# Two-step lag for the high/low split of rotated q/k tiles in the projection stage

A Trainium2 kernel in raw Bass, reviewed for correctness before it was run.

## The reference

~~~python
import numpy as np
import jax
import jax.numpy as jnp
def _softmax(x, axis=-1):
    return jax.nn.softmax(x, axis=axis)
def _gelu(x):
    return jax.nn.gelu(x, approximate=True)
def _silu(x):
    return jax.nn.silu(x)
def _sigmoid(x):
    return jax.nn.sigmoid(x)
def _layernorm(x, axis=-1, eps=1e-05):
    m = jnp.mean(x, axis=axis, keepdims=True)
    v = jnp.var(x, axis=axis, keepdims=True)
    return (x - m) / jnp.sqrt(v + eps)
def _scatter_add(tgt, idx, src, axis=0):
    return tgt.at[idx].add(src)
def _segment_sum(src, seg, n):
    return jax.ops.segment_sum(src, seg, n)
kernel_name = 'mk_seq_postln_d1_jaxref_r4_ab91af'
def setup_inputs(seed: int=0):
    np.random.seed(seed)
    _w = jnp.asarray
    def _L0_attn_setup():
        import jax, jax.numpy as jnp
        import numpy as np
        H, HKV, HD = (16, 4, 128)
        def _rope(x, cos, sin):
            xr = x.reshape(*x.shape[:-1], HD // 2, 2)
            a, b = (xr[..., 0], xr[..., 1])
            c = cos[None, :, None, :]
            s = sin[None, :, None, :]
            return jnp.stack([a * c - b * s, a * s + b * c], axis=-1).reshape(x.shape)
        key = jax.random.key(seed)
        ks = jax.random.split(key, 5)
        B, T, C = (2, 512, 512)
        std = 0.02
        return {'x': jax.random.normal(ks[0], (B, T, C), jnp.float32), 'Wq': jax.random.normal(ks[1], (C, H * HD), jnp.float32) * std, 'bq': jnp.zeros((H * HD,), jnp.float32), 'Wk': jax.random.normal(ks[2], (C, HKV * HD), jnp.float32) * std, 'bk': jnp.zeros((HKV * HD,), jnp.float32), 'Wv': jax.random.normal(ks[3], (C, HKV * HD), jnp.float32) * std, 'bv': jnp.zeros((HKV * HD,), jnp.float32), 'Wo': jax.random.normal(ks[4], (H * HD, C), jnp.float32) * std, 'bo': jnp.zeros((C,), jnp.float32)}
    _L0_attn_in = _L0_attn_setup()
    def _L0_ffn_setup():
        import jax, jax.numpy as jnp
        import numpy as np
        TOP_K = 8
        CAPACITY = 256
        key = jax.random.key(seed)
        k1, k2, k3, k4 = jax.random.split(key, 4)
        B, S, H, E, I = (2, 256, 512, 64, 192)
        hidden_states = jax.random.normal(k1, (B, S, H), dtype=jnp.float32)
        router_weight = jax.random.normal(k2, (E, H), dtype=jnp.float32) * 0.02
        gate_up_proj = jax.random.normal(k3, (E, H, 2 * I), dtype=jnp.float32) * 0.02
        down_proj = jax.random.normal(k4, (E, I, H), dtype=jnp.float32) * 0.02
        return {'hidden_states': hidden_states, 'router_weight': router_weight, 'gate_up_proj': gate_up_proj, 'down_proj': down_proj}
    _L0_ffn_in = _L0_ffn_setup()
    _d = {'L0_attn_x': _L0_attn_in['x'], 'L0_attn_Wq': _L0_attn_in['Wq'], 'L0_attn_bq': _L0_attn_in['bq'], 'L0_attn_Wk': _L0_attn_in['Wk'], 'L0_attn_bk': _L0_attn_in['bk'], 'L0_attn_Wv': _L0_attn_in['Wv'], 'L0_attn_bv': _L0_attn_in['bv'], 'L0_attn_Wo': _L0_attn_in['Wo'], 'L0_attn_bo': _L0_attn_in['bo'], 'L0_ffn_router_weight': _L0_ffn_in['router_weight'], 'L0_ffn_gate_up_proj': _L0_ffn_in['gate_up_proj'], 'L0_ffn_down_proj': _L0_ffn_in['down_proj']}
    _x0 = _d['L0_attn_x']
    _d['L0_attn_x'] = jax.random.normal(jax.random.fold_in(jax.random.key(seed), 1), (1, 2048, 512), dtype=_x0.dtype)
    del _x0
    return _d
def reference(L0_attn_x, L0_attn_Wq, L0_attn_bq, L0_attn_Wk, L0_attn_bk, L0_attn_Wv, L0_attn_bv, L0_attn_Wo, L0_attn_bo, L0_ffn_router_weight, L0_ffn_gate_up_proj, L0_ffn_down_proj):
    def _L0_attn_ref(x, Wq, bq, Wk, bk, Wv, bv, Wo, bo):
        import jax, jax.numpy as jnp
        import numpy as np
        H, HKV, HD = (16, 4, 128)
        def _rope(x, cos, sin):
            xr = x.reshape(*x.shape[:-1], HD // 2, 2)
            a, b = (xr[..., 0], xr[..., 1])
            c = cos[None, :, None, :]
            s = sin[None, :, None, :]
            return jnp.stack([a * c - b * s, a * s + b * c], axis=-1).reshape(x.shape)
        B, T, C = x.shape
        G = H // HKV
        q = (x @ Wq + bq).reshape(B, T, H, HD)
        k = (x @ Wk + bk).reshape(B, T, HKV, HD)
        v = (x @ Wv + bv).reshape(B, T, HKV, HD)
        theta = 1.0 / 10000.0 ** (jnp.arange(0, HD, 2, dtype=jnp.float32) / HD)
        freqs = jnp.arange(T, dtype=jnp.float32)[:, None] * theta[None, :]
        cos, sin = (jnp.cos(freqs), jnp.sin(freqs))
        q = _rope(q, cos, sin)
        k = _rope(k, cos, sin)
        q = q.transpose(0, 2, 1, 3).reshape(B, G, HKV, T, HD)
        k = k.transpose(0, 2, 1, 3)
        v = v.transpose(0, 2, 1, 3)
        scale = 1.0 / np.sqrt(H).astype(np.float32)
        scores = jnp.einsum('bgjtd,bjsd->bgjts', q, k) * scale
        mask = jnp.tril(jnp.ones((T, T), dtype=bool))
        scores = jnp.where(mask[None, None, None], scores, -jnp.inf)
        wei = jax.nn.softmax(scores, axis=-1)
        out = jnp.einsum('bgjts,bjsd->bgjtd', wei, v)
        out = out.transpose(0, 3, 1, 2, 4).reshape(B, T, H * HD)
        return out @ Wo + bo
    def _L0_ffn_ref(hidden_states, router_weight, gate_up_proj, down_proj):
        import jax, jax.numpy as jnp
        import numpy as np
        TOP_K = 8
        CAPACITY = 256
        B, S, H = hidden_states.shape
        E = router_weight.shape[0]
        K, C = (TOP_K, CAPACITY)
        x = hidden_states.reshape(-1, H)
        logits = x @ router_weight.T
        probs = jax.nn.softmax(logits, axis=-1)
        topw, topi = jax.lax.top_k(probs, K)
        topw = topw / jnp.sum(topw, axis=-1, keepdims=True)
        flat_e = topi.reshape(-1)
        oh = jax.nn.one_hot(flat_e, E, dtype=jnp.int32)
        pos = jnp.take_along_axis(jnp.cumsum(oh, axis=0), flat_e[:, None], axis=1)[:, 0] - 1
        x_rep = jnp.repeat(x, K, axis=0)
        xe = jnp.zeros((E, C, H), x.dtype).at[flat_e, pos].set(x_rep, mode='drop')
        gu = jnp.einsum('ech,ehf->ecf', xe, gate_up_proj)
        g, u = jnp.split(gu, 2, axis=-1)
        h = jax.nn.silu(g) * u
        ye = jnp.einsum('eci,eih->ech', h, down_proj)
        valid = pos < C
        y_flat = jnp.where(valid[:, None], ye[flat_e, jnp.minimum(pos, C - 1)], 0.0)
        y = jnp.sum(y_flat.reshape(-1, K, H) * topw.reshape(-1, K)[..., None], axis=1)
        return y.reshape(B, S, H)
    x = L0_attn_x
    x = _layernorm(x + _L0_attn_ref(x, L0_attn_Wq, L0_attn_bq, L0_attn_Wk, L0_attn_bk, L0_attn_Wv, L0_attn_bv, L0_attn_Wo, L0_attn_bo), axis=-1)
    x = _layernorm(x + _L0_ffn_ref(x, L0_ffn_router_weight, L0_ffn_gate_up_proj, L0_ffn_down_proj), axis=-1)
    return x
_drawn_inputs = setup_inputs
def setup_inputs(seed=0):
    import zlib
    import numpy as np
    out = dict(_drawn_inputs(seed))
    spreads = {'L0_attn_bq': (0.0, 0.8),
     'L0_attn_bk': (0.0, 0.8),
     'L0_attn_bv': (0.0, 0.1),
     'L0_attn_bo': (0.0, 0.1)}
    factors = {'L0_attn_Wq': 3.572,
     'L0_attn_Wk': 3.514,
     'L0_ffn_router_weight': 5.471,
     'L0_ffn_gate_up_proj': 4.936,
     'L0_ffn_down_proj': 4.934}
    for name, (base, spread) in spreads.items():
        noise = np.random.default_rng([zlib.crc32(name.encode()), seed]).standard_normal(out[name].shape)
        drawn = base * np.exp(spread * noise) if base else spread * noise
        out[name] = jnp.asarray(drawn.astype(out[name].dtype))
    for name, factor in factors.items():
        out[name] = (out[name] * factor).astype(out[name].dtype)
    return out
~~~

## The kernel before

This version passed the check below.

Parts that the change does not touch are left out, as marked.

~~~python
from contextlib import ExitStack
import numpy as np
import concourse.bass as bass
from concourse import mybir
F32 = mybir.dt.float32
F32R = mybir.dt.float32r
BF16 = mybir.dt.bfloat16
I32 = mybir.dt.int32
U32 = mybir.dt.uint32
ALU = mybir.AluOpType
ACT = mybir.ActivationFunctionType
AX_X = mybir.AxisListType.X
P = 128
T = 2048
C = 512
H, HKV, HD = 16, 4, 128
G = H // HKV
E, TOPK, CAP = 64, 8, 256
I = 192
IT = I - P
NB = T // P
NC = C // P
NT = T // 512
EPS = 1e-5
MASKED = -1.0e30
HI, LO = 0, 1
SLOTS = E * CAP
CH = CAP // P
WO_EARLY = 12
def loop(eng, n, body):
    body(0, True)
    with eng.Fori(1, n) as i:
        body(i, False)
def wait_alone(eng, passed, sem, value):
    eng.wait_ge(sem, value)
    eng.sem_inc(passed, 1)
def split3(a, b):
    return ((a[LO], b[HI]), (a[HI], b[LO]), (a[HI], b[HI]))
def stage_project(nc, passed, x, wqk, wv, bv, cos, sin, ident_d, qk_d, v_d):
    NH = H + HKV
    with ExitStack() as ctx:
        def sb(name, shape, dt=F32):
            return ctx.enter_context(nc.sbuf_tensor("p1_" + name, shape, dt))
        def ps(name, shape):
            return ctx.enter_context(nc.psum_tensor("p1_" + name, shape, F32))
        def sem(name):
            return ctx.enter_context(nc.semaphore("p1_" + name))
        ident = sb("ident", [P, P])
        xraw = [sb(f"xraw{k}", [P, C]) for k in range(2)]
        xt = [[sb(f"xt{k}{s}", [P, NC, P], F32R) for s in "hl"] for k in range(2)]
        xT = [sb(f"xT{s}", [P, NC, T], F32R) for s in "hl"]
        wv_raw = sb("wv_raw", [P, NC * C])
        wv_s = [sb(f"wv{s}", [P, NC * C], F32R) for s in "hl"]
        bv_b = sb("bv_b", [P, C])
        vfull = [sb(f"vfull{k}", [P, C]) for k in range(2)]
        vout = [sb(f"vout{k}", [P, HKV, 2, HD], F32R) for k in range(2)]
        cosT, sinT = sb("cosT", [P, T]), sb("sinT", [P, T])
        w_raw = [sb(f"w_raw{k}", [P, NC * P + 1]) for k in range(2)]
        bias = [sb(f"bias{k}", [P, 1]) for k in range(2)]
        w_s = [[sb(f"w{k}{s}", [P, NC * P], F32R) for s in "hl"] for k in range(2)]
        qb = [sb(f"qb{k}", [P, 512]) for k in range(2)]
        sw = [sb(f"sw{k}", [P, 512]) for k in range(2)]
        rc = [sb(f"rc{k}", [P, 512]) for k in range(2)]
        rs = [sb(f"rs{k}", [P, 512]) for k in range(2)]
        qr = [sb(f"qr{k}", [P, 512]) for k in range(NT)]
        qout = [sb(f"qout{k}", [P, NT, 2, 512], F32R) for k in range(2)]
        pt = [ps(f"pt{k}", [P, NC, P]) for k in range(2)]
        pv = [ps(f"pv{k}", [P, C]) for k in range(2)]
        pq = [ps(f"pq{k}", [P, 512]) for k in range(NT)]
        x_in = [sem(f"x_in{k}") for k in range(2)]
        ident_in, const_in, wv_in = sem("ident_in"), sem("const_in"), sem("wv_in")
        wv_hi, wv_lo = sem("wv_hi"), sem("wv_lo")
        xt_done, xt_hi, xt_lo = sem("xt_done"), sem("xt_hi"), sem("xt_lo")
        hi_kept, lo_kept = sem("hi_kept"), sem("lo_kept")
        v_mm, v_full, v_hi, v_lo = sem("v_mm"), sem("v_full"), sem("v_hi"), sem("v_lo")
        v_out = [sem(f"v_out{k}") for k in range(2)]
        w_in = [sem(f"w_in{k}") for k in range(2)]
        w_hi, w_lo = sem("w_hi"), sem("w_lo")
        q_mm, q_swap, q_prod = sem("q_mm"), sem("q_swap"), sem("q_prod")
        q_rot, q_hi, q_lo = sem("q_rot"), sem("q_hi"), sem("q_lo")
        q_out = [sem(f"q_out{k}") for k in range(2)]
        block = ctx.enter_context(nc.Block())
        @block.sync
        def _(sp):
            sp.dma_start(ident[:], ident_d).then_inc(ident_in, 16)
            for k in range(2):
                sp.dma_start(xraw[k][:], x[k * P:(k + 1) * P, :]).then_inc(x_in[k], 16)
            sp.dma_start(wv_raw[:], wv).then_inc(wv_in, 16)
            sp.dma_start(bv_b[:], bv.partition_broadcast(P)).then_inc(wv_in, 16)
            def load_x(tb, k):
                sp.wait_ge(xt_done, tb - 1)
                sp.dma_start(xraw[k][:], x[bass.ds(tb * P, P), :]).then_inc(x_in[k], 16)
            def store_v(tb, k):
                sp.wait_ge(v_lo, tb + 1)
                sp.dma_start(v_d[bass.ds(tb, 1)].rearrange("o j p h d -> p (o j) h d"),
                             vout[k][:].bitcast(F32)).then_inc(v_out[k], 16)
            for k in range(2):
                load_x(2 + k, k)
            for k in range(2):
                sp.dma_start(w_raw[k][:], wqk[k]).then_inc(w_in[k], 16)
            sp.dma_start(cosT[:], cos).then_inc(const_in, 16)
            sp.dma_start(sinT[:], sin).then_inc(const_in, 16)
            with sp.Fori(2, NB // 2) as i:
                for k in range(2):
                    load_x(i * 2 + k, k)
                    store_v(i * 2 + (k - 4), k)
            for tb in range(NB - 4, NB):
                store_v(tb, tb % 2)
            def head_step(i, first, last=False):
                for k in range(2):
                    n = i * 2 + k
                    if not last:
                        sp.wait_ge(w_lo, n + 1)
                        sp.dma_start(w_raw[k][:], wqk[bass.ds(n + 2, 1)].rearrange("o p m -> (o p) m")
                                     ).then_inc(w_in[k], 16)
                    for t in range(NT):
                        sp.wait_ge(q_lo, n * NT + (t + 1))
                        sp.dma_start(qk_d[bass.ds(n, 1), :, t].rearrange("o p h t -> (o p) h t"),
                                     qout[k][:, t].bitcast(F32)).then_inc(q_out[k], 16)
            with sp.Fori(0, NH // 2 - 1) as i:
                head_step(i, False)
            head_step(NH // 2 - 1, False, last=True)
            for k in range(2):
                sp.wait_ge(v_out[k], 16 * (NB // 2))
                sp.wait_ge(q_out[k], 16 * NT * (NH // 2))
        @block.tensor
        def _(pe):
            def transposes(tb, k, i, early):
                pe.wait_ge(x_in[k], i * 16 + 16)
                if not early:
                    pe.wait_ge(xt_lo, tb - 1)
                for c in range(NC):
                    last = nc.tensor.transpose(pt[k][:, c, :], xraw[k][:, c * P:(c + 1) * P], ident[:])
                last.then_inc(xt_done, 1)
            def project_v(tb, k, early):
                pe.wait_ge(xt_lo, tb + 1)
                if not early:
                    pe.wait_ge(v_full, tb - 1)
                for n, (a, b) in enumerate(split3(xt[k], wv_s)):
                    for c in range(NC):
                        last = nc.tensor.matmul(pv[k][:], a[:, c, :], b[:, c * C:(c + 1) * C],
                                                start=(n == 0 and c == 0), stop=(n == 2 and c == NC - 1))
                last.then_inc(v_mm, 1)
            pe.wait_ge(ident_in, 16)
            transposes(0, 0, 0, True)
            pe.wait_ge(wv_lo, 1)
            transposes(1, 1, 0, True)
            project_v(0, 0, True)
            transposes(2, 0, 1, False)
            project_v(1, 1, True)
            with pe.Fori(1, NB // 2 - 1) as i:
                transposes(i * 2 + 1, 1, i, False)
                project_v(i * 2, 0, False)
                transposes(i * 2 + 2, 0, i + 1, False)
                project_v(i * 2 + 1, 1, False)
            transposes(NB - 1, 1, NB // 2 - 1, False)
            project_v(NB - 2, 0, False)
            project_v(NB - 1, 1, False)
            pe.wait_ge(hi_kept, NB)
            pe.wait_ge(lo_kept, NB)
            def head_step(i, first):
                for k in range(2):
                    n = i * 2 + k
                    pe.wait_ge(w_lo, n + 1)
                    for t in range(NT):
                        if not (first and k == 0):
                            pe.wait_ge(q_swap, n * NT + t - NT + 1)
                        for m, (a, b) in enumerate(split3(w_s[k], xT)):
                            for c in range(NC):
                                last = nc.tensor.matmul(pq[t][:], a[:, c * P:(c + 1) * P],
                                                        b[:, c, t * 512:(t + 1) * 512],
                                                        start=(m == 0 and c == 0), stop=(m == 2 and c == NC - 1))
                        last.then_inc(q_mm, 1)
            loop(pe, NH // 2, head_step)
        @block.scalar
        def _(act):
            act.wait_ge(wv_in, 32)
            nc.scalar.copy(wv_s[HI][:], wv_raw[:]).then_inc(wv_hi, 1)
            def x_hi(tb, k, early):
                act.wait_ge(xt_done, tb + 1)
                if not early:
                    act.wait_ge(v_mm, tb - 1)
                    act.wait_ge(hi_kept, tb - 1)
                    act.wait_ge(lo_kept, tb - 1)
                nc.scalar.copy(xt[k][HI][:], pt[k][:]).then_inc(xt_hi, 1)
            def v_hi_part(tb, k, i, early):
                act.wait_ge(v_full, tb + 1)
                if not early:
                    act.wait_ge(v_out[k], i * 16)
                nc.scalar.copy(vout[k][:, :, HI, :], vfull[k][:].rearrange("p (j d) -> p j d", j=HKV)
                               ).then_inc(v_hi, 1)
            for k in range(2):
                x_hi(k, k, True)
            for k in range(2):
                x_hi(2 + k, k, False)
                v_hi_part(k, k, 0, True)
            with act.Fori(1, NB // 2 - 1) as i:
                for k in range(2):
                    x_hi(i * 2 + (2 + k), k, False)
                    v_hi_part(i * 2 + k, k, i, False)
            for k in range(2):
                v_hi_part(NB - 2 + k, k, NB // 2 - 1, False)
            def weights_hi(n, k, i, early):
                act.wait_ge(w_in[k], i * 16 + 16)
                if not early:
                    act.wait_ge(q_mm, n * NT - NT)
                nc.scalar.copy(bias[k][:], w_raw[k][:, NC * P:])
                nc.scalar.copy(w_s[k][HI][:], w_raw[k][:, 0:NC * P]).then_inc(w_hi, 1)
            def swap(q, n, k, t, early):
                act.wait_ge(q_mm, q + 1)
                if not early:
                    act.wait_ge(q_prod, q - 1)
                half = HD // 2
                if t == 0:
                    act.wait_ge(w_hi, n + 1)
                nc.scalar.activation(qb[t % 2][:], pq[t][:], ACT.Identity, bias=bias[k][:])
                nc.scalar.activation(sw[t % 2][0:half, :], pq[t][half:P, :], ACT.Identity, bias=bias[k][half:P])
                nc.scalar.activation(sw[t % 2][half:P, :], pq[t][0:half, :], ACT.Identity, bias=bias[k][0:half]
                                     ).then_inc(q_swap, 1)
            def q_hi_part(q, k, t, i, early):
                act.wait_ge(q_rot, q + 1)
                if t == 0 and not early:
                    act.wait_ge(q_out[k], i * (16 * NT))
                nc.scalar.copy(qout[k][:, t, HI, :], qr[t][:]).then_inc(q_hi, 1)
            weights_hi(0, 0, 0, True)
            def head_step(i, first, last=False):
                for k in range(2):
                    n = i * 2 + k
                    for t in range(NT):
                        q = i * (2 * NT) + (k * NT + t)
                        swap(q, n, k, t, first and k == 0 and t < 2)
                        if t > 0:
                            q_hi_part(q - 1, k, t - 1, i, first)
                        elif k > 0:
                            q_hi_part(q - 1, 0, NT - 1, i, first)
                        elif not first:
                            q_hi_part(q - 1, 1, NT - 1, i, False)
                        if t == 0 and not (last and k == 1):
                            weights_hi(n + 1, 1 - k, i + k, first and k == 0)
            head_step(0, True)
            with act.Fori(1, NH // 2 - 1) as i:
                head_step(i, False)
            head_step(NH // 2 - 1, False, last=True)
            q_hi_part(NH * NT - 1, 1, NT - 1, NH // 2 - 1, False)
        @block.vector
        def _(dve):
            dve.wait_ge(wv_hi, 1)
            nc.vector.tensor_tensor(wv_s[LO][:], wv_raw[:], wv_s[HI][:].bitcast(F32), ALU.subtract
                                    ).then_inc(wv_lo, 1)
            def x_lo(tb, k):
                dve.wait_ge(xt_hi, tb + 1)
                nc.vector.tensor_tensor(xt[k][LO][:], pt[k][:], xt[k][HI][:].bitcast(F32), ALU.subtract
                                        ).then_inc(xt_lo, 1)
            def keep_lo(tb, k):
                dve.wait_ge(xt_lo, tb + 1)
                nc.vector.tensor_copy(xT[LO][:, :, bass.ds(tb * P, P)], xt[k][LO][:].bitcast(F32)).then_inc(lo_kept, 1)
            def v_bias(tb, k, early):
                dve.wait_ge(v_mm, tb + 1)
                if not early:
                    dve.wait_ge(v_lo, tb - 1)
                nc.vector.tensor_tensor(vfull[k][:], pv[k][:], bv_b[:], ALU.add).then_inc(v_full, 1)
            def v_lo_part(tb, k):
                dve.wait_ge(v_hi, tb + 1)
                nc.vector.tensor_tensor(vout[k][:, :, LO, :], vfull[k][:].rearrange("p (j d) -> p j d", j=HKV),
                                        vout[k][:, :, HI, :].bitcast(F32), ALU.subtract).then_inc(v_lo, 1)
            for k in range(2):
                x_lo(k, k)
                keep_lo(k, k)
            def step(i, first):
                for k in range(2):
                    tb = i * 2 + k
                    x_lo(tb + 2, k)
                    v_bias(tb, k, first)
                    keep_lo(tb + 2, k)
                    v_lo_part(tb, k)
            step(0, True)
            with dve.Fori(1, NB // 2 - 1) as i:
                step(i, False)
            for k in range(2):
                v_bias(NB - 2 + k, k, False)
                v_lo_part(NB - 2 + k, k)
            def weights_lo(n, k):
                dve.wait_ge(w_hi, n + 1)
                nc.vector.tensor_tensor(w_s[k][LO][:], w_raw[k][:, 0:NC * P], w_s[k][HI][:].bitcast(F32), ALU.subtract
                                        ).then_inc(w_lo, 1)
            def q_products(q, t, early):
                dve.wait_ge(q_swap, q + 1)
                if not early:
                    dve.wait_ge(q_rot, q - 1)
                k, cols = t % 2, slice(t * 512, (t + 1) * 512)
                nc.vector.tensor_tensor(rc[k][:], qb[k][:], cosT[:, cols], ALU.mult)
                nc.vector.tensor_tensor(rs[k][:], sw[k][:], sinT[:, cols], ALU.mult).then_inc(q_prod, 1)
            def q_lo_part(q, k, t):
                dve.wait_ge(q_hi, q + 1)
                nc.vector.tensor_tensor(qout[k][:, t, LO, :], qr[t][:], qout[k][:, t, HI, :].bitcast(F32),
                                        ALU.subtract).then_inc(q_lo, 1)
            dve.wait_ge(const_in, 32)
            weights_lo(0, 0)
            def head_step(i, first, last=False):
                for k in range(2):
                    n = i * 2 + k
                    if not (last and k == 1):
                        weights_lo(n + 1, 1 - k)
                    for t in range(NT):
                        q_products(n * NT + t, t, first and k == 0 and t < 2)
                        if t > 0:
                            q_lo_part(n * NT + t - 1, k, t - 1)
                        elif k > 0:
                            q_lo_part(n * NT - 1, 0, NT - 1)
                        elif not first:
                            q_lo_part(n * NT - 1, 1, NT - 1)
            head_step(0, True)
            with dve.Fori(1, NH // 2 - 1) as i:
                head_step(i, False)
            head_step(NH // 2 - 1, False, last=True)
            q_lo_part(NH * NT - 1, 1, NT - 1)
        @block.gpsimd
        def _(pool):
            def keep_hi(i, first):
                for k in range(2):
                    wait_alone(pool, passed, xt_hi, i * 2 + (k + 1))
                    nc.gpsimd.tensor_copy(xT[HI][:, :, bass.ds((i * 2 + k) * P, P)], xt[k][HI][:].bitcast(F32)
                                          ).then_inc(hi_kept, 1)
            loop(pool, NB // 2, keep_hi)
            def sum_products(i, first):
                for k in range(2):
                    for t in range(NT):
                        q = i * (2 * NT) + (k * NT + t)
                        pool.wait_ge(q_prod, q + 1)
                        if not (first and k == 0):
                            pool.wait_ge(q_lo, q - (NT - 1))
                        nc.gpsimd.tensor_tensor(qr[t][:], rc[t % 2][:], rs[t % 2][:], ALU.add).then_inc(q_rot, 1)
            loop(pool, NH // 2, sum_products)
def stage_attend(nc, passed, ident_d, mask_d, qk_d, v_d, o_d, wo, wo_raw, wo_in):
    U = NB * G
    blk = lambda u: u // G
    width = lambda u: (blk(u) + 1) * P
    ngrp = lambda u: 1 if width(u) <= 1024 else 2
    ntr = lambda u: -(-(blk(u) + 1) // 4)
    SG = [0]
    TG = [0]
    for u in range(U):
        SG.append(SG[-1] + ngrp(u))
        TG.append(TG[-1] + ntr(u))
    PAIRS = U // 2
    KEEP = 5
    LAG = 3
    WEIGH = LAG + 2
    OUT = WEIGH + 2
    def score_group(u, a):
        return (u % 2) if ngrp(u) == 1 else a
    before, last_use = {}, {}
    for u in [u - U for u in range(U)] + list(range(U)):
        for a in range(ngrp(u % U)):
            s = score_group(u % U, a)
            before[(u, a)] = last_use.get(s)
            last_use[s] = SG[u % U] + a - (SG[U] if u < 0 else 0)
    with ExitStack() as ctx:
        def sb(name, shape, dt=F32):
            return ctx.enter_context(nc.sbuf_tensor("p2_" + name, shape, dt))
        def ps(name, shape):
            return ctx.enter_context(nc.psum_tensor("p2_" + name, shape, F32))
        def sem(name):
            return ctx.enter_context(nc.semaphore("p2_" + name))
        ident = sb("ident", [P, P])
        identb = sb("identb", [P, P], BF16)
        maskb = sb("maskb", [P, P], BF16)
        maskf = sb("maskf", [P, P])
        kT = sb("kT", [P, NT, 2, 512], F32R)
        v = sb("v", [P, NB, 2, HD], F32R)
        k_next = sb("k_next", [P, 2, 512], F32R)
        v_next = sb("v_next", [P, 4, 2, HD], F32R)
        q = [sb(f"q{k}", [P, G, 2, 512], F32R) for k in range(2)]
        prob = [sb(f"prob{k}", [P, T]) for k in range(KEEP)]
        pT = [[sb(f"pT{k}{s}", [P, NB, 2, P], F32R) for s in "hl"] for k in range(2)]
        oT = [sb(f"oT{k}", [P, 2, 2, P], F32R) for k in range(2)]
        nmax, nmax1 = sb("nmax", [P, KEEP]), sb("nmax1", [P, KEEP])
        nm = sb("nm", [P, KEEP])
        rsum = sb("rsum", [P, KEEP, 2])
        part = sb("part", [P, KEEP])
        den = sb("den", [P, KEEP])
        inv = sb("inv", [P, KEEP])
        S = ps("S", [P, 2, 1024])
        TP = [ps(f"TP{k}", [P, 4, P]) for k in range(2)]
        O = [ps(f"O{k}", [P, 2, P]) for k in range(2)]
        const_in, const_ready = sem("const_in"), sem("const_ready")
        next_in, k_first, v_first, v_free = sem("next_in"), sem("k_first"), sem("v_first"), sem("v_free")
        k_in = [None] + [sem(f"k_in{c}") for c in range(1, NT)]
        v_in = [None] + [sem(f"v_in{c}") for c in range(1, NT)]
        q_in = [sem(f"q_in{k}") for k in range(2)]
        scored, max_part, max_ready, exped = sem("scored"), sem("max_part"), sem("max_ready"), sem("exped")
        den_ready, inv_ready, normed = sem("den_ready"), sem("inv_ready"), sem("normed")
        turned, turn_hi, turn_lo = sem("turned"), sem("turn_hi"), sem("turn_lo")
        weighed, o_hi, o_lo = sem("weighed"), sem("o_hi"), sem("o_lo")
        o_out = [sem(f"o_out{k}") for k in range(2)]
        FREE = 2
        block = ctx.enter_context(nc.Block())
        def load_q(sp, j, tc):
            sp.dma_start(q[tc % 2][:].bitcast(F32), qk_d[bass.ds(j * G, G), :, tc]
                         .rearrange("g p h t -> p g h t")).then_inc(q_in[tc % 2], 16)
        def load_next(sp, j):
            sp.dma_start(k_next[:].bitcast(F32), qk_d[bass.ds(j + H, 1), :, 0].rearrange("o p h t -> (o p) h t")
                         ).then_inc(next_in, 16)
            sp.dma_start(v_next[:].bitcast(F32), v_d[0:4, bass.ds(j, 1)].rearrange("b o p h d -> (o p) b h d")
                         ).then_inc(next_in, 16)
        def load_k(sp, j):
            for c in range(1, NT):
                sp.dma_start(kT[:, c].bitcast(F32), qk_d[bass.ds(j + H, 1), :, c].rearrange("o p h t -> (o p) h t")
                             ).then_inc(k_in[c], 16)
        def load_v(sp, j):
            for c in range(1, NT):
                sp.dma_start(v[:, c * 4:(c + 1) * 4, :, :].bitcast(F32), v_d[c * 4:(c + 1) * 4, bass.ds(j, 1)]
                             .rearrange("b o p h d -> (o p) b h d")).then_inc(v_in[c], 16)
        def lagged(i, lag, first):
            u = i - lag
            return (u, 0) if u >= 0 else None if first else (u + U, 1)
        def steps(eng, step, tail):
            def body(j, first):
                for i in range(U):
                    step(j, i, first)
            loop(eng, HKV, body)
            for i in range(U, U + tail + 1):
                step(HKV - 1, i, False)
        @block.sync
        def _(sp):
            sp.dma_start(ident[:], ident_d).then_inc(const_in, 16)
            sp.dma_start(maskf[:], mask_d).then_inc(const_in, 16)
            load_next(sp, 0)
            load_q(sp, 0, 0)
            def store(j, p):
                b, g = blk(2 * p), 2 * p % G
                sp.wait_ge(o_lo, j * PAIRS + (p + 1 + FREE))
                sp.dma_start(o_d[b, :, bass.ds(j, 1), g:g + 2].rearrange("p o g h t -> p (o g) h t"),
                             oT[p % 2][:].bitcast(F32)).then_inc(o_out[p % 2], 16)
            def head(j, first=False, last=False):
                if not first:
                    sp.wait_ge(scored, j * SG[U])
                load_k(sp, j)
                load_q(sp, j, 1)
                if not first:
                    store(j - 1, PAIRS - 2)
                    sp.wait_ge(weighed, j * PAIRS + FREE)
                load_v(sp, j)
                if not first:
                    store(j - 1, PAIRS - 1)
                for p in range(PAIRS - 2):
                    store(j, p)
                    if p == 5 and not last:
                        sp.wait_ge(k_first, j + 1)
                        sp.wait_ge(v_first, j + 1)
                        load_next(sp, j + 1)
                    if p in (6, 14, 22):
                        tc = p // 8
                        sp.wait_ge(scored, j * SG[U] + SG[16 * tc + 16])
                        if tc < 2:
                            load_q(sp, j, tc + 2)
                        elif not last:
                            load_q(sp, j + 1, 0)
            head(0, first=True)
            with sp.Fori(1, HKV - 1) as j:
                head(j)
            sp.dma_start(wo_raw[:], wo[:, 0:WO_EARLY, :]).then_inc(wo_in, 16)
            head(HKV - 1, last=True)
            for p in (PAIRS - 2, PAIRS - 1):
                store(HKV - 1, p)
            for k in range(2):
                sp.wait_ge(o_out[k], HKV * (8 * PAIRS))
        @block.tensor
        def _(pe):
            def scores(j, u, a, first):
                b, g, tc = blk(u), u % G, u // 16
                if u == 0:
                    pe.wait_ge(k_first, j + 1)
                elif u % 16 == 0 and a == 0:
                    pe.wait_ge(k_in[tc], j * 16 + 16)
                if u % 16 == 0 and a == 0:
                    pe.wait_ge(q_in[tc % 2], j * 32 + (16 + 16 * (tc // 2)))
                qs = [q[tc % 2][:, g, s, (b % 4) * P:(b % 4 + 1) * P] for s in (HI, LO)]
                if not (first and before[(u, a)] < 0):
                    pe.wait_ge(exped, j * SG[U] + (before[(u, a)] + 1))
                s = score_group(u, a)
                for c0 in range(a * 1024, min(width(u), a * 1024 + 1024), 512):
                    w = min(512, width(u) - c0)
                    out = S[:, s, c0 - a * 1024:c0 - a * 1024 + w]
                    for n, (x, y) in enumerate(split3(qs, [kT[:, c0 // 512, s2, 0:w] for s2 in (HI, LO)])):
                        mm = nc.tensor.matmul(out, x, y, start=(n == 0), stop=(n == 2))
                    if c0 + w == width(u):
                        mm = nc.tensor.matmul(S[:, s, width(u) - P - a * 1024:width(u) - a * 1024], identb[:],
                                              maskb[:], start=False, stop=True, skip_group_check=True)
                mm.then_inc(scored, 1)
            def turn(j, back, u, t):
                if t % 2 == 0:
                    pe.wait_ge(normed, j * SG[U] + (SG[u] + t // 2 + 1 - back * SG[U]))
                n = TG[u] + t
                pe.wait_ge(turn_lo, j * TG[U] + (n + 1 - back * TG[U]))
                for s in range(4 * t, min(4 * t + 4, blk(u) + 1)):
                    mm = nc.tensor.transpose(TP[n % 2][:, s % 4, :], prob[u % KEEP][:, s * P:(s + 1) * P], ident[:])
                mm.then_inc(turned, 1)
            def weigh(j, back, p, part):
                nb = blk(2 * p) + 1
                cut = (nb + 1) // 2
                if part == 0:
                    if p == 0:
                        pe.wait_ge(v_first, j + 1)
                    elif p % 8 == 0:
                        pe.wait_ge(v_in[p // 8], j * 16 + 16)
                    pe.wait_ge(turn_lo, j * TG[U] + (TG[2 * p + 2] + FREE - back * TG[U]))
                    pe.wait_ge(o_lo, j * PAIRS + (p + 1 - back * PAIRS))
                for s in (range(cut), range(cut, nb))[part]:
                    for n, (x, y) in enumerate(split3([v[:, s, h, :] for h in (HI, LO)],
                                                      [pT[p % 2][h][:, s, :, :] for h in (HI, LO)])):
                        mm = nc.tensor.matmul(O[p % 2][:], x, y, start=(s == 0 and n == 0),
                                              stop=(s == nb - 1 and n == 2))
                        if s == nb - 1 and n == 2:
                            mm.then_inc(weighed, 1)
                        elif p == PAIRS - 1 and s == cut - 1 and n == 2:
# ... lines 517 to 645 left out
def stage_route(nc, passed, x, wo, bo, rw, ident_d, lower_d, o_d, x1_d, slot_d, comb, wcomb, wo_raw, wo_in):
    with ExitStack() as ctx:
        def sb(name, shape, dt=F32):
            return ctx.enter_context(nc.sbuf_tensor("p3_" + name, shape, dt))
        def ps(name, shape):
            return ctx.enter_context(nc.psum_tensor("p3_" + name, shape, F32))
        def sem(name):
            return ctx.enter_context(nc.semaphore("p3_" + name))
        PARTS = 4
# ... lines 655 to 732 left out
        def _(pe):
            PART = H // PARTS
# ... lines 735 to 918 left out
def stage_experts(nc, passed, gu, dn, ident_d, slot_d, x1_d, y_d):
    PAIRS = E // 2
    GU = 3 * P
    with ExitStack() as ctx:
        def sb(name, shape, dt=F32):
            return ctx.enter_context(nc.sbuf_tensor("p4_" + name, shape, dt))
        def ps(name, shape):
            return ctx.enter_context(nc.psum_tensor("p4_" + name, shape, F32))
        def sem(name):
            return ctx.enter_context(nc.semaphore("p4_" + name))
        WCOLS = NC * GU + C
# ... lines 930 to 961 left out
        GUC, DNC = slice(0, NC * GU), slice(NC * GU, WCOLS)
# ... lines 963 to 1214 left out
def stage_combine(nc, passed, x1_d, y_d, comb, wcomb, out):
    with ExitStack() as ctx:
        def sb(name, shape, dt=F32):
            return ctx.enter_context(nc.sbuf_tensor("p5_" + name, shape, dt))
        def sem(name):
            return ctx.enter_context(nc.semaphore("p5_" + name))
# ... lines 1221 to 1267 left out
        def _(dve):
            nc.vector.memset(eps[:], EPS).then_inc(eps_ready, 1)
            STEPS = TOPK + 1
# ... lines 1271 to 1305 left out
def build(nc, x, wqk, wv, bv, cos, sin, ident, mask, lower, wo, bo, rw, gu, dn, out):
    qk_d = nc.dram_tensor("qk_scratch", [H + HKV, HD, NT, 2, 512], F32, kind="Internal").ap()
    v_d = nc.dram_tensor("v_scratch", [NB, HKV, P, 2, HD], F32, kind="Internal").ap()
    o_d = nc.dram_tensor("o_scratch", [NB, HD, HKV, G, 2, P], F32, kind="Internal").ap()
    x1_d = nc.dram_tensor("x1_scratch", [T, C], F32, kind="Internal").ap()
    slot_d = nc.dram_tensor("slot_scratch", [SLOTS, 1], I32, kind="Internal").ap()
    y_d = nc.dram_tensor("y_scratch", [SLOTS, C], F32, kind="Internal").ap()
    with ExitStack() as ctx:
        comb = ctx.enter_context(nc.sbuf_tensor("comb", [P, NB, TOPK], F32))
        wcomb = ctx.enter_context(nc.sbuf_tensor("wcomb", [P, NB, TOPK], F32))
        passed = ctx.enter_context(nc.semaphore("passed"))
        stage_project(nc, passed, x, wqk, wv, bv, cos, sin, ident, qk_d, v_d)
        with nc.sbuf_tensor("wo_raw", [P, WO_EARLY, C], F32) as wo_raw, nc.semaphore("wo_in") as wo_in:
# ... lines 1319 to 1351 left out
_ORDER = ["x", "wqk", "wv", "bv", "cos", "sin", "ident", "mask", "lower", "wo", "bo", "rw", "gu", "dn"]
_INS = ["L0_attn_x", "L0_attn_Wq", "L0_attn_bq", "L0_attn_Wk", "L0_attn_bk", "L0_attn_Wv", "L0_attn_bv", "L0_attn_Wo",
        "L0_attn_bo", "L0_ffn_router_weight", "L0_ffn_gate_up_proj", "L0_ffn_down_proj"]
def kernel(**inputs):
# ... lines 1356 to 1360 left out
    for name in _ORDER:
        a = np.ascontiguousarray(arrays[name])
        feed[f"in_{name}"] = a
        args.append(nc.dram_tensor(f"in_{name}", a.shape, mybir.dt.from_np(a.dtype), kind="ExternalInput").ap())
    out = nc.dram_tensor("out", [T, C], F32, kind="ExternalOutput").ap()
# ... lines 1366 to 1369 left out
~~~

## The change

In the q/k projection, the Scalar engine rounds each rotated tile to its high part and the Vector engine subtracts to get the low part. The change runs both splits two tiles behind the current one instead of one. The round trip through Scalar, Vector and GpSimd then has a full extra step to finish before either engine waits for its result. Two tail calls replace one at the end, so that the last two tiles are still split and stored.

~~~diff
--- before.py
+++ after.py
@@ -228,21 +228,22 @@
                     n = i * 2 + k
                     for t in range(NT):
                         q = i * (2 * NT) + (k * NT + t)
                         swap(q, n, k, t, first and k == 0 and t < 2)
-                        if t > 0:
-                            q_hi_part(q - 1, k, t - 1, i, first)
+                        if t >= 2:
+                            q_hi_part(q - 2, k, t - 2, i, first)
                         elif k > 0:
-                            q_hi_part(q - 1, 0, NT - 1, i, first)
+                            q_hi_part(q - 2, 0, t + NT - 2, i, first)
                         elif not first:
-                            q_hi_part(q - 1, 1, NT - 1, i, False)
+                            q_hi_part(q - 2, 1, t + NT - 2, i, False)
                         if t == 0 and not (last and k == 1):
                             weights_hi(n + 1, 1 - k, i + k, first and k == 0)
             head_step(0, True)
             with act.Fori(1, NH // 2 - 1) as i:
                 head_step(i, False)
             head_step(NH // 2 - 1, False, last=True)
-            q_hi_part(NH * NT - 1, 1, NT - 1, NH // 2 - 1, False)
+            for t in (NT - 2, NT - 1):
+                q_hi_part(NH * NT - NT + t, 1, t, NH // 2 - 1, False)
         @block.vector
         def _(dve):
             dve.wait_ge(wv_hi, 1)
             nc.vector.tensor_tensor(wv_s[LO][:], wv_raw[:], wv_s[HI][:].bitcast(F32), ALU.subtract
@@ -302,19 +303,20 @@
                     if not (last and k == 1):
                         weights_lo(n + 1, 1 - k)
                     for t in range(NT):
                         q_products(n * NT + t, t, first and k == 0 and t < 2)
-                        if t > 0:
-                            q_lo_part(n * NT + t - 1, k, t - 1)
+                        if t >= 2:
+                            q_lo_part(n * NT + (t - 2), k, t - 2)
                         elif k > 0:
-                            q_lo_part(n * NT - 1, 0, NT - 1)
+                            q_lo_part(n * NT + (t - 2), 0, t + NT - 2)
                         elif not first:
-                            q_lo_part(n * NT - 1, 1, NT - 1)
+                            q_lo_part(n * NT + (t - 2), 1, t + NT - 2)
             head_step(0, True)
             with dve.Fori(1, NH // 2 - 1) as i:
                 head_step(i, False)
             head_step(NH // 2 - 1, False, last=True)
-            q_lo_part(NH * NT - 1, 1, NT - 1)
+            for t in (NT - 2, NT - 1):
+                q_lo_part(NH * NT - NT + t, 1, t)
         @block.gpsimd
         def _(pool):
             def keep_hi(i, first):
                 for k in range(2):
~~~

## The check

The check is the build for the chip, then a run in the instruction-level simulator with its race detector on. The run must end, and the outputs must be finite and agree with the reference within bounds. The ways it can end:

A. it passes
B. a data race: two accesses to the same memory (SBUF, PSUM or DRAM) that nothing orders, a PSUM bank conflict among them
C. a semaphore race: a wait that different increments can meet, or an increment or clear that is not ordered with a wait and can change what the wait sees
D. deadlock or hang: instructions wait on each other for ever, whether the build finds the cycle, the simulator stops, or the run times out
E. NaN or inf turns up in an output or on the way
F. wrong values: finite, but they differ from the reference by more than the check allows
G. a read of memory that was never written or still holds another tile's data, or an access out of bounds
H. the build refuses the kernel: no space, an operand or instruction that the hardware rules do not allow, or a check of the builder such as low-precision accumulation
I. the chip stops the program with an error

## The review, before the run

Let q = n*NT + t, with NT = 4 and 80 tiles in all.

**Indices and counts.** For `t >= 2` the split takes tile t-2 of the same head. For t = 0 and 1 it takes tiles 2 and 3 of the previous head through `t + NT - 2`. In the first trip with k = 0 and t < 2 nothing is split. The tails cover tiles 78 and 79. Scalar and Vector therefore each make 80 splits in tile order, and `q_hi` and `q_lo` both end at 80. The final `q_out` wait of 640 per buffer is met. Safe.

**qr.** GpSimd's sum(q) waits for `q_lo` ≥ q-3, so lo(q-4) is complete, and hi(q-4) before it. Vector issues lo(q-4) straight after products(q-2), ahead of products(q). Four `qr` buffers are enough for the longer lag. Safe.

**qb/sw and rc/rs.** `act.wait_ge(q_prod, q - 1)` and `dve.wait_ge(q_rot, q - 1)` do not depend on the lag. Safe.

**qout.** The guard `if t == 0 and not early` sees tile 0 only from the `t >= 2` branch at t = 2. There k and i belong to the current head, so `i * (16 * NT)` is the right count. Tiles 2 and 3, split one head later, follow that wait in Scalar order. The next stores cannot be issued before it, so no later DMA can fill the count. Safe.

**PSUM.** The matmul into `pq[t]` still waits for swap(q-4) through `q_swap`. Safe.

**Deadlock.** At the start of head n, Vector waits in `weights_lo(n+1)` for `w_hi`. Scalar reaches that increment after swap(4n) and hi(4n-2). These need products(4n-2) and lo(4n-6), both earlier in Vector order, and sum(4n-2) on GpSimd, which needs only those two. SP's load of weights n+2 follows lo(4n-1), which Vector runs in head n at t = 1. The weights are needed in head n+1. No cycle.

**w_raw and w_s.** `w_lo` and `q_mm` order these as before.

**bias: least trust.** `weights_hi(n+1, 1-k)` runs in head n at t = 0 and begins with `nc.scalar.copy(bias[k][:], ...)`, which overwrites the bias of head n-1. The last readers are the three activations of swap(4n-1), also on Scalar.

- Before the change, hi(4n-1) stood between the two. Its wait `q_rot` ≥ 4n implied sum(4n-1), products(4n-1) and a completed swap(4n-1). That chain ordered the overwrite, although no line says so.
- Now hi(4n-2) stands there and waits only for `q_rot` ≥ 4n-1, which proves swap(4n-2).
- `q_prod` ≥ 4n-1 in swap(4n) also reaches only swap(4n-2).
- `q_mm` ≥ 4n+1 reaches mm(4n), which waited only for `q_swap` ≥ 4n-3.
- `w_hi` and `w_in` go back to earlier work.

Concretely, for n = 1: `weights_hi(2, 0)` overwrites `bias[0]`, read by swap(3). The waits before it in head 1 are `q_mm` ≥ 5, `q_prod` ≥ 3, `w_hi` ≥ 2, `q_rot` ≥ 3, `w_in[0]` and `q_mm` ≥ 4. None needs `q_swap` = 4. Only Scalar's issue order separates the read from the write.

Whether that counts depends on how the detector treats a write after a read on one engine. The old code suggests that it asks for a semaphore. Vector waits on its own `v_lo` before rewriting `vfull`, although `v_lo_part` has already waited for Scalar's read through `v_hi`. Scalar's `lo_kept` wait in `x_hi` likewise serves only to keep Vector's `x_lo` behind Vector's own `keep_lo`. These are the only other buffers of this stage that one engine both reads and rewrites. The Trainium skill's VectorE page warns that a same-engine read-after-write needs a wait. It does not measure this direction, and the Scalar queue is strict FIFO, so the values would probably be right on the chip.

**Numerics, shapes, build rules.** No operand, dtype or arithmetic changes. Negative offsets such as `n * NT + (t - 2)` have a precedent in `i * 2 + (k - 4)`.

Chances: A 0.33, B 0.59, C 0.01, D 0.03, E 0.005, F 0.015, G 0.005, H 0.01, I 0.005.

Forecast: B

## The result

The version failed with a data race.

~~~text
RaceCondition: Single-core race (core 0)
WRITE(p1_bias0) without proper synchronization with prior op READ(p1_bias0) which is Activation instruction #48, but this WRITE is only synchronized with Activation instructions through #46.
Prior Instruction I-706 : ACT Activation wait:S[p1_q_prod]>=2 out=[dt.float32@p1_qb1_set:[[512, 128], [1, 512]]] in=[dt.float32@p1_pq3_set:[[512, 128], [1, 512]], dt.float32@p1_bias0_set:[[1, 128], [1, 1]], 1, 0] func=ActivationFunctionType.Identity 
Current Instruction I-721 : ACT TensorCopy wait:S[p1_q_mm]>=4 out=[dt.float32@p1_bias0_set:[[1, 128], [1, 1]]] in=[dt.float32@p1_w_raw0_set+512:[[513, 128], [1, 1]]] 
~~~

## The repair

A later version passed the same check. Against the failing version:

~~~diff
--- before.py
+++ after.py
@@ -198,18 +198,19 @@
                 for k in range(2):
                     x_hi(i * 2 + (2 + k), k, False)
                     v_hi_part(i * 2 + k, k, i, False)
             for k in range(2):
                 v_hi_part(NB - 2 + k, k, NB // 2 - 1, False)
             def weights_hi(n, k, i, early):
                 act.wait_ge(w_in[k], i * 16 + 16)
                 if not early:
                     act.wait_ge(q_mm, n * NT - NT)
+                    act.wait_ge(q_swap, n * NT - NT)
                 nc.scalar.copy(bias[k][:], w_raw[k][:, NC * P:])
                 nc.scalar.copy(w_s[k][HI][:], w_raw[k][:, 0:NC * P]).then_inc(w_hi, 1)
             def swap(q, n, k, t, early):
                 act.wait_ge(q_mm, q + 1)
                 if not early:
                     act.wait_ge(q_prod, q - 1)
                 half = HD // 2
                 if t == 0:
                     act.wait_ge(w_hi, n + 1)
@@ -294,28 +295,28 @@
             def q_lo_part(q, k, t):
                 dve.wait_ge(q_hi, q + 1)
                 nc.vector.tensor_tensor(qout[k][:, t, LO, :], qr[t][:], qout[k][:, t, HI, :].bitcast(F32),
                                         ALU.subtract).then_inc(q_lo, 1)
             dve.wait_ge(const_in, 32)
             weights_lo(0, 0)
             def head_step(i, first, last=False):
                 for k in range(2):
                     n = i * 2 + k
-                    if not (last and k == 1):
-                        weights_lo(n + 1, 1 - k)
                     for t in range(NT):
                         q_products(n * NT + t, t, first and k == 0 and t < 2)
                         if t >= 2:
                             q_lo_part(n * NT + (t - 2), k, t - 2)
                         elif k > 0:
                             q_lo_part(n * NT + (t - 2), 0, t + NT - 2)
                         elif not first:
                             q_lo_part(n * NT + (t - 2), 1, t + NT - 2)
+                        if t == 0 and not (last and k == 1):
+                            weights_lo(n + 1, 1 - k)
             head_step(0, True)
             with dve.Fori(1, NH // 2 - 1) as i:
                 head_step(i, False)
             head_step(NH // 2 - 1, False, last=True)
             for t in (NT - 2, NT - 1):
                 q_lo_part(NH * NT - NT + t, 1, t)
         @block.gpsimd
         def _(pool):
             def keep_hi(i, first):
~~~

## Which parts matter

Each of these was run through the same check:

- only the part of the repair at lines 207 to 207 (from `nc.scalar.copy(bias[k][:], w_raw[k][:, NC * P:])`) of the failing version: passed the check
- only the part of the repair at lines 303 to 304 (from `if not (last and k == 1):`) of the failing version: deadlocked ("DeadlockException: Deadlock detected! / simulate(): machine quiescent with 5 timeline(s) still parked — deadlock: /   core 0 I-1042: parked on SemWait { wait: SyncWait { sync_type: semaphore, id: 124, ant_name: Some("p1_q_swap"), wait_mode: sem_ge_imm, wait_value: Some(5), wait_reg: None }, receive_overhead_ns: 11 }")
- only the part of the repair at lines 313 to 313 (from `head_step(0, True)`) of the failing version: failed with a data race ("RaceCondition: Single-core race (core 0) / WRITE(p1_w1l) without proper synchronization with prior op WRITE(p1_w1l) which is DVE instruction #67, but this WRITE is only synchronized with DVE instructions through #66. / Prior Instruction I-1024 : DVE TensorTensor wait:S[p1_w_hi]>=2 out=[dt.float32r@p1_w1l_set:[[512, 128], [1, 512]]] in=[dt.float32@p1_w_raw1_set:[[513, 128], [1, 512]], dt.float32@p1_w1h_set:[[512, 128], [1, 512]]] op=AluOpType.subtract  update:S[p1_w_lo]++1")

## Why

**The fault.** `bias[k]` is written and read on Scalar alone. `weights_hi` writes it with `nc.scalar.copy(bias[k][:], w_raw[k][:, NC * P:])`, and the three activations of `swap` read it. Nothing in `weights_hi` waits for those reads: it waits for `w_in` and, when not early, for `q_mm`.

Before the change the order came from a neighbouring line. In head 1 at t = 0, Scalar ran swap(4), then hi(3), then `weights_hi(2, 0, ...)`. In hi(3), `act.wait_ge(q_rot, q + 1)` asked for 4. That needs sum(3), which needs `q_prod` ≥ 4. That in turn needs products(3), which waited for `q_swap` ≥ 4, the last instruction of swap(3). So all reads of `bias[0]` for head 0 were proved finished.

With the two-tile lag, hi(2) stands in that place and asks only for `q_rot` ≥ 3, which proves swap(2). The other waits prove no more:

- `q_prod` ≥ 3 in swap(4) also reaches only swap(2).
- `q_mm` ≥ 5 and `q_mm` ≥ 4 concern matmuls that waited at most for `q_swap` ≥ 1.

**The message.** The prior instruction waits for `S[p1_q_prod]>=2`, reads `p1_pq3` and writes `p1_qb1`. Since `q - 1` is 2, this is the first activation of swap(3). The current instruction waits for `S[p1_q_mm]>=4`, so `n * NT - NT` is 4 and n is 2.

Scalar's instruction numbers agree, counted from one:

- The `wv_s` copy, 16 x copies and 16 v copies make 33.
- `weights_hi(0)` ends at 35, swap(0) at 38, `weights_hi(1)` at 40, swap(1) at 43 and swap(2) at 46.
- hi(0) is 47 and swap(3) starts at 48.

"Only synchronized ... through #46" therefore means through swap(2), as the waits give. The same gap recurs for every later head; the tool stopped at the first.

**What repairs it.** The line that matters is `act.wait_ge(q_swap, n * NT - NT)`. The last reader of the bias being overwritten is tile 3 of head n-2, which is tile 4n-5. Its `swap` raises `q_swap` to 4n-4, exactly the value awaited. That increment sits on the last of the three activations and comes earlier in Scalar's order, so the wait adds no cycle. This line alone passed. It states the missing dependency and so cures the race under the checker's rule.

**What has nothing to do with it.** Moving `weights_lo` behind `q_products` on Vector leaves Scalar's waits unchanged. Each of its two halves was also run alone, and each broke something new:

- With the old call deleted and none added, only `weights_lo(0, 0)` remains. The tensor engine waits for `w_lo` ≥ 2 before head 1. Scalar's swap(4) then waits for `q_mm` ≥ 5. Vector's products(4) waits for `q_swap` ≥ 5, the parked wait in the message. The bias copy for head 2 comes after swap(4) in Scalar's order, so it is never reached.
- With the new call added and the old one kept, `weights_lo(1, 1)` runs twice in head 0. Two Vector writes of `p1_w1l` then have no wait between them that proves the first one finished.

The whole move without the `q_swap` wait was not run; by the trace above the bias race would remain. The runs do not show what the move gains.

## On a chip

Probably only the checker objects: the PSUM page of the Trainium skill calls the ScalarE queue strict FIFO, and by the code seven other Scalar instructions stand between the flagged read (#48) and the bias copy. The same-engine hazard that the skill reports as measured is a read after a write, not this write after a read, and no chip run is shown.

## The review in hindsight

The forecast was right, and so was the place. The deciding step was to ask which wait had ordered the overwrite of `bias` in the old code, and to find that it was the `q_rot` wait inside the neighbouring `q_hi_part`, "although no line says so". The review then listed the waits ahead of `weights_hi(2, 0)`, most of them with numbers, and found that "None needs `q_swap` = 4". That is the pair the tool reported and the value the repair waits for.

The remaining doubt was whether the detector takes one engine's program order as enough. The review settled it towards B from the kernel's own habits, the `v_lo` wait ahead of `vfull` and the `lo_kept` wait in `x_hi`, and still left 0.33 for a pass. The result confirms that reading for a write after a read on Scalar. The partial run that doubled `weights_lo` shows the same for two writes on Vector.

## What to carry to other kernels

When work is moved to a longer lag, list every buffer whose reuse was ordered by a wait inside the moved code, buffers that the moved code never touches included. Recompute with numbers what the remaining waits prove at each reuse. A buffer that one engine both reads and rewrites counts too: in the two cases it flagged here, this race detector accepted neither Scalar's nor Vector's program order alone as synchronization. State the dependency at the overwrite, with a wait on the semaphore that the last reader increments.
